# A change to a kernel

A Trainium2 kernel in Tile for eight cores. Each change is traced through the code before it is run; then its result is given, and at the end why.

## The inputs

From the reference program:

~~~python
kernel_name = 'mk_xattn_seq_d1_seqx_r4_088bf2'
~~~

The reference program's inputs, by name, type and shape, before any split over the cores:

~~~text
x: bfloat16 [8, 112, 320]
ctx_2048: bfloat16 [8, 375, 512]
fside_S_0: bfloat16 [112]
L0_xattn_W_q: bfloat16 [320, 320]
L0_xattn_W_k: bfloat16 [512, 320]
L0_xattn_W_v: bfloat16 [512, 320]
L0_xattn_W_k_ip: bfloat16 [512, 320]
L0_xattn_W_v_ip: bfloat16 [512, 320]
L0_xattn_W_out: bfloat16 [320, 320]
L0_xattn_b_out: bfloat16 [320]
~~~

## The kernel

This version passes the check below.

~~~python
import numpy as np
import ml_dtypes
from concourse import mybir
BF = mybir.dt.bfloat16
F32 = mybir.dt.float32
ACT = mybir.ActivationFunctionType
ALU = mybir.AluOpType
AX = mybir.AxisListType
ET = mybir.EngineType
S, C, T, E = 112, 320, 375, 512
H, DH, NT = 20, 16, 4
TX = T - NT
TP = 384
TCH = [(0, 128), (128, 128), (256, 115)]
TROW = [128, 128, 119]
COFF = [0, 128, 192]
CORES = ("core_a", "core_b", "hbm")
BANK = 2048
W4 = 4 * S
QP = W4 + 16
OP = 8 * S + 16
OCH = [(0, 0), (64, 64), (192, 0)]
G1H = 12
LO, HI = 1e-15, 1e15
IPLIM = 40.0
GC = 3 * H + H * NT
def input_shard_spec():
    return {"x": (CORES, None, None), "ctx_2048": (CORES, None, None)}
def _consts():
    m = np.zeros((128, 10), np.float32)
    p = np.arange(128)
    m[:, 0] = 0.25 * ((p // 16) % 2 == 0)
    m[:, 1] = 0.25 * ((p // 16) % 2 == 1)
    m[p, 2 + p // 16] = 1.0
    return m
def kernel(tc, ins, outs):
    nc = tc.nc
    x, ctx, fs = ins["x"], ins["ctx_2048"], ins["fside_S_0"]
    wq, wk, wv = ins["L0_xattn_W_q"], ins["L0_xattn_W_k"], ins["L0_xattn_W_v"]
    wki, wvi, wo, bo = (ins["L0_xattn_W_k_ip"], ins["L0_xattn_W_v_ip"],
                        ins["L0_xattn_W_out"], ins["L0_xattn_b_out"])
    out = outs[0]
    cst_d = nc.inline_tensor(_consts().astype(ml_dtypes.bfloat16), name="cst")
    V, A, P, M = nc.vector, nc.scalar, nc.gpsimd, nc.tensor
    with tc.sbuf_pool(name="sb", bufs=1) as sb, tc.psum_pool(name="ps", bufs=1) as ps:
        def st(shape, dt, name):
            return sb.tile(shape, dt, name=name)
        cnt = [0]
        def pt(bank, shape, dt=F32):
            cnt[0] += 1
            return ps.tile(shape, dt, name=f"ps{cnt[0]}", tag=f"ps{cnt[0]}", offset=bank * BANK)
        cst = st([128, 10], BF, "cst_s")
        hm = st([128, 2], F32, "hm")
        ident = st([128, 128], BF, "ident")
        cx = st([128, 3, E], BF, "cx")
        xs = st([S, C], BF, "xs")
        wqs = st([128, 3, C], BF, "wqs")
        wos = st([128, 3, C], BF, "wos")
        wks = st([128, 4, C], BF, "wks")
        wvs = st([128, 4, C], BF, "wvs")
        wkis = st([128, 4, C], BF, "wkis")
        wvis = st([128, 4, C], BF, "wvis")
        fss = st([S, 1], BF, "fss")
        bos = st([1, C], BF, "bos")
        warm = st([128, 512], BF, "warm")
        tiny = st([128, 1], F32, "tiny")
        textT = st([128, 4, TP], BF, "textT")
        xT = st([128, 3, S], BF, "xT")
        qB = st([128, 2, 3, S], BF, "qB")
        kT = st([128, 3, TP], BF, "kT")
        G = st([128, 3, TX], BF, "G")
        VA = st([128, 3, H, DH + 1 + NT], BF, "VA")
        ones = st([128, 128], BF, "ones")
        eall = st([128, 3, 3, OP], BF, "eall")
        pall = st([128, 5, 3, QP], BF, "pall")
        kB = st([128, 3, 32], BF, "kB")
        vB = st([128, 3, 80], BF, "vB")
        ipn = st([128, NT], F32, "ipn")
        ipr = st([128, NT], F32, "ipr")
        ipp = st([128, 2, 3, NT], F32, "ipp")
        tip = st([128, 3, NT], F32, "tip")
        gm = st([S, GC], BF, "gm")
        cl = st([S, H, 4], F32, "cl")
        bad = st([1, 1], mybir.dt.int32, "bad")
        ipsq = st([128, 4, NT], BF, "ipsq")
        cm = st([128, H], F32, "cm")
        ipa = st([S, H, NT], F32, "ipa")
        vw = [st([128, C], BF, f"vw{g}") for g in range(2)]
        txt = st([S, H, DH], BF, "txt")
        pip = [st([S, 128], BF, f"pip{g}") for g in range(2)]
        fsf = st([S, 1], F32, "fsf")
        txtT = st([128, 3, S], BF, "txtT")
        pipT = [st([128, S], BF, f"pipT{g}") for g in range(2)]
        mine = st([S, C], BF, "mine")
        r4 = lambda w: w[:, :].rearrange("(c p) f -> p c f", p=128)
        for i, q in ((0, nc.sync), (1, nc.scalar), (2, nc.sync)):
            n = TROW[i]
            q.dma_start(out=cx[0:n, i, :], in_=ctx[0, i * 128:i * 128 + n, :])
        nc.scalar.dma_start(out=wks[:], in_=r4(wk))
        nc.sync.dma_start(out=xs[:], in_=x[0])
        nc.sync.dma_start(out=cst[:], in_=cst_d[:, :])
        nc.sync.dma_start(out=wqs[:, 0:2, :], in_=wq[0:256, :].rearrange("(c p) f -> p c f", p=128))
        nc.sync.dma_start(out=wqs[64:128, 2, :], in_=wq[256:320, :])
        nc.sync.dma_start(out=wvs[:], in_=r4(wv))
        nc.sync.dma_start(out=wkis[:], in_=r4(wki))
        nc.sync.dma_start(out=wvis[:], in_=r4(wvi))
        nc.sync.dma_start(out=wos[:, 0, :], in_=wo[0:128, :])
        nc.sync.dma_start(out=wos[64:128, 1, :], in_=wo[128:192, :])
        nc.sync.dma_start(out=wos[:, 2, :], in_=wo[192:320, :])
        nc.sync.dma_start(out=fss[:], in_=fs[:].unsqueeze(1))
        nc.sync.dma_start(out=bos[:], in_=bo[:].unsqueeze(0))
        V.memset(warm[:], 0.0)
        V.memset(tiny[:], 1.0)
        P.memset(ident[:], 1.0)
        P.affine_select(ident[:], ident[:], pattern=[[-1, 128]], compare_op=ALU.is_equal, fill=0.0,
                        base=0, channel_multiplier=1)
        P.memset(textT[:, :, T:TP], 0.0)
        P.memset(wqs[0:64, 2, :], 0.0)
        P.memset(ones[:], 1.0)
        P.memset(cm[:], -0.5)
        P.tensor_copy(hm[:], cst[:, 0:2])
        P.memset(VA[:, :, :, DH:DH + 1], 1.0)
        P.memset(eall[:, 0:2, :, 8 * S:], 0.0)
        P.memset(eall[:, 2, :, W4:W4 + 16], 0.0)
        P.memset(vB[:], 0.0)
        P.memset(pall[:, :, :, W4:], 0.0)
        P.memset(wos[0:64, 1, :], 0.0)
        P.memset(pip[0][:], 0.0)
        P.memset(pip[1][:], 0.0)
        P.memset(vw[0][:], 0.0)
        P.memset(vw[1][:], 0.0)
        with tc.manual_schedule(engines={ET.PE, ET.Activation, ET.DVE}):
            A.preload_act_table_set("natural_log_exp_and_others")
            A.activation(tiny[:], tiny[:], ACT.Exp)
            wp = pt(7, [128, 512])
            for _ in range(5):
                M.matmul(wp[:], lhsT=warm[:, 0:128], rhs=warm[:], start=True, stop=True)
            for i in range(3):
                n = TROW[i]
                p = pt(i, [128, 4, 128], BF)
                for c in range(4):
                    M.transpose(p[:, c, 0:n], cx[0:n, i, c * 128:(c + 1) * 128], ident[0:n, 0:n])
                (A.copy if i == 1 else V.tensor_copy)(textT[:, :, i * 128:i * 128 + n], p[:, :, 0:n])
            M.matmul(wp[:], lhsT=warm[:, 0:128], rhs=warm[:], start=True, stop=True)
            def kt(j, b):
                p = pt(b, [128, TP])
                for c in range(4):
                    M.matmul(p[:], lhsT=wks[:, c, COFF[j]:COFF[j] + 128], rhs=textT[:, c, :], start=c == 0, stop=c == 3)
                A.copy(kT[:, j, :], p[:])
            def gram(i, b):
                o, n = TCH[i]
                p = pt(b, [128, T - o])
                for c in range(4):
                    M.matmul(p[0:n, :], lhsT=textT[:, c, o:o + n], rhs=textT[:, c, o:T], start=c == 0, stop=c == 3)
                V.tensor_copy(G[0:n, i, o:o + n], p[0:n, 0:n])
                V.tensor_copy(tip[0:n, i, :], p[0:n, TX - o:])
                if i < 2:
                    A.mul(G[0:n, i, o + n:TX], p[0:n, n:TX - o], 2.0)
            def ipnorm():
                n2p = pt(7, [128, NT])
                for c in range(4):
                    M.matmul(n2p[:], lhsT=ones[:], rhs=ipsq[:, c, :], start=c == 0, stop=c == 3)
                V.tensor_scalar(ipn[:], n2p[:], 1e-24, 4.0, ALU.max, ALU.mult)
                P.tensor_tensor(ipr[:], ipn[:], cm[:, 0:NT], ALU.pow)
            def rnd(o, i):
                r0 = 2 if o == 2 else 0
                nr = 4 - r0
                p = pt(r0, [128, nr, 512])
                for r in range(r0, 4):
                    M.matmul(p[:, r - r0, 0:2 * S].rearrange("p (e s) -> p e s", e=2), lhsT=kT[32 * r:32 * r + 32, o, i * 128:i * 128 + 128],
                             rhs=qB[32 * r:32 * r + 32, :, o, :], start=True, stop=True)
                n = TCH[i][1]
                A.activation(eall[0:n, o, i, 0:nr * 2 * S].rearrange("p (r f) -> p r f", r=nr), p[0:n, :, 0:2 * S], ACT.Exp)
            def vproj(i):
                o, n = TCH[i]
                p = pt(7, [128, C])
                for c in range(4):
                    M.matmul(p[0:n, :], lhsT=textT[:, c, o:o + n], rhs=wvs[:, c, :], start=c == 0, stop=c == 3)
                A.copy(VA[0:n, i, :, 0:DH], p[0:n, :].rearrange("p (h d) -> p h d", h=H))
                P.tensor_tensor(VA[0:n, i, :, DH + 1:], tip[0:n, i, :].unsqueeze(1).broadcast_to([n, H, NT]),
                                ipr[0:n, :].unsqueeze(1).broadcast_to([n, H, NT]), ALU.mult)
            def eT(q, i, n):
                b = (q % 2) * W4
                return eall[0:n, q // 2, i, b:b + W4]
            def y(q, jj):
                oj, nj = TCH[jj]
                p = pt(4 + jj, [128, W4])
                for i in range(jj + 1):
                    n = TCH[i][1]
                    M.matmul(p[0:nj, :], lhsT=G[0:n, i, oj:oj + nj], rhs=eT(q, i, n), start=i == 0, stop=i == jj)
                V.tensor_tensor(pall[0:nj, q, jj, 0:W4], eT(q, jj, nj), p[0:nj, :], ALU.mult)
            def av(q, a, a0):
                for h in range(4):
                    b = (q % 2) * W4 + h * S
                    for i in range(3):
                        n = TCH[i][1]
                        M.matmul(a[:, a0 + h, 0:21], lhsT=eall[0:n, q // 2, i, b:b + 128], rhs=VA[0:n, i, 4 * q + h, :], start=i == 0, stop=i == 2)
            def nn(q, a, a0, ii=(0, 1, 2)):
                for h in range(4):
                    for i in ii:
                        n = TCH[i][1]
                        M.matmul(a[:, a0 + h, 21:22], lhsT=pall[0:n, q, i, h * S:h * S + 128], rhs=ones[0:n, 0:1], start=i == 0, stop=i == 2)
            def ipproj():
                p = pt(7, [128, 2, 3, NT])
                for g, w in ((0, wkis), (1, wvis)):
                    for j in range(3):
                        o = OCH[j][0] if g else COFF[j]
                        for c in range(4):
                            M.matmul(p[:, g, j, :], lhsT=w[:, c, o:o + 128], rhs=textT[:, c, TX:T], start=c == 0, stop=c == 3)
                V.tensor_copy(ipp[:], p[:])
                for j in range(3):
                    for g in range(2):
                        lo = OCH[j][1] if g else 0
                        nh = (128 - lo) // 16
                        c0 = 4 * (OCH[j][0] + lo) // 16
                        d = vB[lo:128, j, c0:c0 + nh * NT] if g else kB[:, j, :]
                        h0 = 2 + lo // 16
                        P.tensor_tensor(
                            d.rearrange("p (h m) -> p h m", m=NT),
                            ipp[lo:128, g, j, :].unsqueeze(1).broadcast_to([128 - lo, nh, NT]),
                            cst[lo:128, h0:h0 + nh].unsqueeze(2).broadcast_to([128 - lo, nh, NT]), ALU.mult)
            def ipscore():
                p = pt(7, [S, H * NT])
                for j in range(3):
                    k0 = 16 if j == 2 else 0
                    for e in range(2):
                        M.matmul(p[:, 32 * j:32 * j + 32 - k0], lhsT=qB[:, e, j, :], rhs=kB[:, j, k0:], start=e == 0, stop=e == 1)
                V.tensor_copy(ipa[:].rearrange("p h m -> p (h m)"), p[:])
                V.tensor_scalar(cl[:], ipa[:], -IPLIM, IPLIM, ALU.max, ALU.min)
                V.tensor_tensor(gm[:, 3 * H:].rearrange("p (h m) -> p h m", m=NT), cl[:], ipa[:], ALU.is_equal)
            def vwmm(b):
                for g, (h0, nh) in enumerate(((0, G1H), (G1H, H - G1H))):
                    p = pt(b + g, [128, C])
                    for j in range(3):
                        M.matmul(p[0:nh * NT, :], lhsT=vB[:, j, h0 * NT:(h0 + nh) * NT], rhs=wos[:, j, :], start=j == 0, stop=j == 2)
                    A.copy(vw[g][0:nh * NT, :], p[0:nh * NT, :])
            class Grp:
                def __init__(self, g, h0, nh, a, tag=""):
                    self.g, self.h0, self.nh, self.a = g, h0, nh, a
                    t = lambda name, shape: st(shape, F32, f"{name}{g}{tag}")
                    self.D, self.D2, self.L, self.y, self.dn = (t(k, [S, nh]) for k in ("D", "D2", "L", "y", "dn"))
                    self.cl = t("cl", [S, nh, 2])
                    self.sm = t("sm", [S, nh, NT])
                def bc(self, v):
                    return v.unsqueeze(2).broadcast_to([S, self.nh, NT])
                def text(self):
                    V.tensor_copy(self.D[:], self.a[0:S, :, DH])
                    V.reciprocal(self.dn[:], self.D[:])
                    V.scalar_tensor_tensor(self.D2[:], self.D[:], 1e-24, self.D[:], ALU.mult, ALU.mult)
                    V.tensor_tensor(txt[:, self.h0:self.h0 + self.nh, :], self.a[0:S, :, 0:DH],
                                    self.dn[:].unsqueeze(2).broadcast_to([S, self.nh, DH]), ALU.mult)
                def rsq(self, h0, nh):
                    A.activation(self.L[:, h0:h0 + nh], self.a[0:S, h0:h0 + nh, 21], ACT.Ln)
                    A.activation(self.y[:, h0:h0 + nh], self.L[:, h0:h0 + nh], ACT.Exp, scale=-0.5)
                def good(self):
                    v = self.a[0:S, :, DH:22:21 - DH]
                    g = gm[:, 3 * self.h0:3 * (self.h0 + self.nh)].rearrange("p (h k) -> p h k", k=3)
                    V.tensor_scalar(self.cl[:], v, LO, HI, ALU.max, ALU.min)
                    V.tensor_tensor(g[:, :, 0:2], self.cl[:], v, ALU.is_equal)
                    V.tensor_tensor(g[:, :, 2], self.cl[:, :, 1], self.D2[:], ALU.is_ge)
                def sem(self):
                    V.tensor_tensor(self.sm[:], self.a[0:S, :, 17:21], self.bc(self.y[:]), ALU.mult)
                def add(self):
                    V.tensor_tensor(self.sm[:], self.sm[:], ipa[:, self.h0:self.h0 + self.nh, :], ALU.add)
                    A.activation(self.sm[:], self.sm[:], ACT.Exp)
                def tot(self):
                    V.tensor_reduce(self.dn[:], self.sm[:], AX.X, ALU.add)
                def inv(self):
                    V.reciprocal(self.dn[:], self.dn[:])
                def prob(self):
                    V.scalar_tensor_tensor(pip[self.g][:, 0:self.nh * NT].rearrange("p (h m) -> p h m", m=NT),
                                           self.sm[:], fsf[:, 0:1], self.bc(self.dn[:]), ALU.mult, ALU.mult)
            tf = txt[:].rearrange("p h d -> p (h d)")
            def res(po):
                for k in range(2):
                    f = slice(160 * k, 160 * k + 160)
                    M.matmul(po[k][:], lhsT=ident[0:S, 0:S], rhs=xs[:, f], start=True, stop=False)
                    M.matmul(po[k][:], lhsT=ones[0:1, 0:S], rhs=bos[:, f], start=False, stop=False)
            def acc(po, l, r, stop=False):
                for k in range(2):
                    M.matmul(po[k][:], lhsT=l, rhs=r[:, 160 * k:160 * k + 160], start=False, stop=stop)
            def outT(b, src, dst, eng):
                p = pt(b, [128, len(src), S], BF)
                for j, t in enumerate(src):
                    M.transpose(p[:, j, :], t, ident[0:S, 0:S])
                for j, t in enumerate(dst):
                    eng(t, p[:, j, :])
            V.tensor_tensor(ipsq[:], textT[:, :, TX:T], textT[:, :, TX:T], ALU.mult)
            kt(0, 4)
            p = pt(3, [128, 3, S], BF)
            for j in range(3):
                M.transpose(p[:, j, :], xs[:, COFF[j]:COFF[j] + 128], ident[0:S, 0:S])
            V.tensor_copy(xT[:], p[:])
            gram(2, 6)
            qp = pt(7, [128, 3, S])
            for j in range(3):
                for k in range(3):
                    M.matmul(qp[:, j, :], lhsT=wqs[:, k, COFF[j]:COFF[j] + 128], rhs=xT[:, k, :], start=k == 0, stop=k == 2)
            V.tensor_scalar(qB[:, 0], qp[:], hm[:, 0:1], None, ALU.mult)
            A.activation(qB[:, 1], qp[:], ACT.Copy, scale=hm[:, 1:2])
            gram(0, 5)
            rnd(0, 0)
            gram(1, 6)
            kt(1, 4)
            ipnorm()
            rnd(0, 1)
            kt(2, 5)
            vproj(0)
            rnd(0, 2)
            vproj(1)
            vproj(2)
            rnd(1, 0)
            y(0, 0), y(0, 1)
            ipproj()
            rnd(1, 1)
            y(0, 2)
            y(1, 0)
            rnd(1, 2)
            y(1, 1)
            ipscore()
            rnd(2, 0)
            y(1, 2)
            a1 = pt(7, [128, G1H, 22])
            av(0, a1, 0)
            nn(0, a1, 0)
            rnd(2, 1)
            y(2, 0), y(2, 1)
            rnd(2, 2)
            av(1, a1, 4)
            nn(1, a1, 4)
            y(2, 2)
            a2 = pt(0, [128, H - G1H, 22])
            av(3, a2, 0)
            y(3, 0), y(3, 1)
            av(2, a1, 8)
            nn(2, a1, 8)
            g1 = Grp(0, 0, G1H, a1)
            g2 = Grp(1, G1H, H - G1H, a2)
            g1.rsq(0, G1H)
            y(3, 2)
            g1.text()
            av(4, a2, 4)
            y(4, 0)
            g1.sem()
            g1.add()
            vwmm(1)
            y(4, 1)
            nn(3, a2, 0)
            g2.rsq(0, 4)
            g1.tot()
            g1.inv()
            y(4, 2)
            V.tensor_copy(fsf[:], fss[:])
            g1.prob()
            g1.good()
            outT(4, [tf[:, 0:128], pip[0][:]], [txtT[:, 0, :], pipT[0][:]], A.copy)
            nn(4, a2, 4)
            g2.rsq(4, 4)
            po = [pt(1 + k, [S, 160]) for k in range(2)]
            res(po)
            g2.sem()
            g2.text()
            g2.add()
            outT(5, [tf[:, 64:192], tf[:, 192:320]], [txtT[:, 1, :], txtT[:, 2, :]], A.copy)
            g2.good()
            acc(po, txtT[:, 0, :], wos[:, 0, :])
            acc(po, pipT[0][:], vw[0][:])
            g2.tot()
            g2.inv()
            fp = pt(6, [1, GC])
            M.matmul(fp[:], lhsT=ones[0:S, 0:1], rhs=gm[:], start=True, stop=True)
            for j in (1, 2):
                acc(po, txtT[:, j, :], wos[:, j, :])
            g2.prob()
            with nc.allow_low_precision(reason="small integer counts"):
                V.tensor_reduce(bad[:], fp[:], AX.X, ALU.add)
            outT(3, [pip[1][:]], [pipT[1][:]], V.tensor_copy)
            acc(po, pipT[1][:], vw[1][:], stop=True)
            A.copy(mine[:, 0:160], po[0][:])
            V.tensor_copy(mine[:, 160:320], po[1][:])
        every = st([S, 8, C], BF, "every")
        with tc.collective(replica_groups=[list(range(8))], shared_outs=[every[:]], sems=1) as cc:
            (recv,) = cc.sems
            cc.remote_dma_broadcast_einops(every[:], mine[:], remote_sem=recv, repeat="R p f -> S p R f")
            cc.wait_inc(recv, 16, acquire=[every[:]])
        nc.sync.dma_start(out=out.rearrange("b s c -> s b c"), in_=every[:])
~~~

## The check

Each version is built for the chip and then run in the instruction-level simulator with its race detector on. The run must end, and the outputs must be finite and agree with the reference within bounds. A version can fail by a data race, a semaphore race, a deadlock, NaN or inf, wrong values, a read of memory that it has not written, or a refusal by the build. The simulator fills memory that was never written with NaN and refuses most reads of bytes that still belong to an earlier tile. Tile gives a tile its slot at its first write; tiles of one tag take their slots in the order in which the code first writes them, while other ready work may be reordered; a deadlock over slots is found when the kernel is built.

## Change 1, to the kernel above

~~~diff
--- before.py
+++ after.py
@@ -1,6 +1,7 @@
 import numpy as np
 import ml_dtypes
 from concourse import mybir
+from concourse.libnrt import PhysicalAddress, get_dma_mask_from_physical, logical_to_physical_core_id
 BF = mybir.dt.bfloat16
 F32 = mybir.dt.float32
 ACT = mybir.ActivationFunctionType
@@ -171,12 +172,12 @@
                              rhs=qB[32 * r:32 * r + 32, :, o, :], start=True, stop=True)
                 n = TCH[i][1]
                 A.activation(eall[0:n, o, i, 0:nr * 2 * S].rearrange("p (r f) -> p r f", r=nr), p[0:n, :, 0:2 * S], ACT.Exp)
-            def vproj(i):
+            def vproj(i, b):
                 o, n = TCH[i]
-                p = pt(7, [128, C])
+                p = pt(b, [128, C])
                 for c in range(4):
                     M.matmul(p[0:n, :], lhsT=textT[:, c, o:o + n], rhs=wvs[:, c, :], start=c == 0, stop=c == 3)
-                A.copy(VA[0:n, i, :, 0:DH], p[0:n, :].rearrange("p (h d) -> p h d", h=H))
+                V.tensor_copy(VA[0:n, i, :, 0:DH], p[0:n, :].rearrange("p (h d) -> p h d", h=H))
                 P.tensor_tensor(VA[0:n, i, :, DH + 1:], tip[0:n, i, :].unsqueeze(1).broadcast_to([n, H, NT]),
                                 ipr[0:n, :].unsqueeze(1).broadcast_to([n, H, NT]), ALU.mult)
             def eT(q, i, n):
@@ -228,12 +229,12 @@
                 V.tensor_copy(ipa[:].rearrange("p h m -> p (h m)"), p[:])
                 V.tensor_scalar(cl[:], ipa[:], -IPLIM, IPLIM, ALU.max, ALU.min)
                 V.tensor_tensor(gm[:, 3 * H:].rearrange("p (h m) -> p h m", m=NT), cl[:], ipa[:], ALU.is_equal)
-            def vwmm(b):
-                for g, (h0, nh) in enumerate(((0, G1H), (G1H, H - G1H))):
-                    p = pt(b + g, [128, C])
-                    for j in range(3):
-                        M.matmul(p[0:nh * NT, :], lhsT=vB[:, j, h0 * NT:(h0 + nh) * NT], rhs=wos[:, j, :], start=j == 0, stop=j == 2)
-                    A.copy(vw[g][0:nh * NT, :], p[0:nh * NT, :])
+            def vwmm(g, b):
+                h0, nh = (0, G1H) if g == 0 else (G1H, H - G1H)
+                p = pt(b, [128, C])
+                for j in range(3):
+                    M.matmul(p[0:nh * NT, :], lhsT=vB[:, j, h0 * NT:(h0 + nh) * NT], rhs=wos[:, j, :], start=j == 0, stop=j == 2)
+                A.copy(vw[g][0:nh * NT, :], p[0:nh * NT, :])
             class Grp:
                 def __init__(self, g, h0, nh, a, tag=""):
                     self.g, self.h0, self.nh, self.a = g, h0, nh, a
@@ -243,10 +244,12 @@
                     self.sm = t("sm", [S, nh, NT])
                 def bc(self, v):
                     return v.unsqueeze(2).broadcast_to([S, self.nh, NT])
-                def text(self):
+                def dd(self):
                     V.tensor_copy(self.D[:], self.a[0:S, :, DH])
+                def rd(self):
                     V.reciprocal(self.dn[:], self.D[:])
                     V.scalar_tensor_tensor(self.D2[:], self.D[:], 1e-24, self.D[:], ALU.mult, ALU.mult)
+                def text(self):
                     V.tensor_tensor(txt[:, self.h0:self.h0 + self.nh, :], self.a[0:S, :, 0:DH],
                                     self.dn[:].unsqueeze(2).broadcast_to([S, self.nh, DH]), ALU.mult)
                 def rsq(self, h0, nh):
@@ -291,24 +294,28 @@
             for j in range(3):
                 M.transpose(p[:, j, :], xs[:, COFF[j]:COFF[j] + 128], ident[0:S, 0:S])
             V.tensor_copy(xT[:], p[:])
-            gram(2, 6)
-            qp = pt(7, [128, 3, S])
+            gram(2, 5)
+            q0 = pt(7, [128, S])
+            q1 = pt(6, [128, 2, S])
             for j in range(3):
                 for k in range(3):
-                    M.matmul(qp[:, j, :], lhsT=wqs[:, k, COFF[j]:COFF[j] + 128], rhs=xT[:, k, :], start=k == 0, stop=k == 2)
-            V.tensor_scalar(qB[:, 0], qp[:], hm[:, 0:1], None, ALU.mult)
-            A.activation(qB[:, 1], qp[:], ACT.Copy, scale=hm[:, 1:2])
-            gram(0, 5)
+                    M.matmul(q1[:, j - 1, :] if j else q0[:], lhsT=wqs[:, k, COFF[j]:COFF[j] + 128], rhs=xT[:, k, :],
+                             start=k == 0, stop=k == 2)
+            for e in range(2):
+                V.tensor_scalar(qB[:, e, 0, :], q0[:], hm[:, e:e + 1], None, ALU.mult)
+            gram(0, 4)
             rnd(0, 0)
-            gram(1, 6)
-            kt(1, 4)
+            for e in range(2):
+                A.activation(qB[:, e, 1:3, :], q1[:], ACT.Copy, scale=hm[:, e:e + 1])
+            gram(1, 7)
+            kt(1, 5)
+            rnd(0, 1)
+            kt(2, 6)
             ipnorm()
-            rnd(0, 1)
-            kt(2, 5)
-            vproj(0)
+            vproj(0, 4)
             rnd(0, 2)
-            vproj(1)
-            vproj(2)
+            vproj(1, 5)
+            vproj(2, 6)
             rnd(1, 0)
             y(0, 0), y(0, 1)
             ipproj()
@@ -338,29 +345,34 @@
             g2 = Grp(1, G1H, H - G1H, a2)
             g1.rsq(0, G1H)
             y(3, 2)
+            g1.dd()
+            g1.rd()
             g1.text()
             av(4, a2, 4)
             y(4, 0)
             g1.sem()
             g1.add()
-            vwmm(1)
             y(4, 1)
             nn(3, a2, 0)
             g2.rsq(0, 4)
             g1.tot()
             g1.inv()
             y(4, 2)
+            vwmm(0, 1)
             V.tensor_copy(fsf[:], fss[:])
             g1.prob()
             g1.good()
-            outT(4, [tf[:, 0:128], pip[0][:]], [txtT[:, 0, :], pipT[0][:]], A.copy)
+            g2.dd()
+            po = [pt(2 + k, [S, 160]) for k in range(2)]
+            res(po)
             nn(4, a2, 4)
             g2.rsq(4, 4)
-            po = [pt(1 + k, [S, 160]) for k in range(2)]
-            res(po)
+            vwmm(1, 1)
+            outT(4, [tf[:, 0:128], pip[0][:]], [txtT[:, 0, :], pipT[0][:]], A.copy)
             g2.sem()
+            g2.rd()
+            g2.add()
             g2.text()
-            g2.add()
             outT(5, [tf[:, 64:192], tf[:, 192:320]], [txtT[:, 1, :], txtT[:, 2, :]], A.copy)
             g2.good()
             acc(po, txtT[:, 0, :], wos[:, 0, :])
@@ -378,9 +390,20 @@
             acc(po, pipT[1][:], vw[1][:], stop=True)
             A.copy(mine[:, 0:160], po[0][:])
             V.tensor_copy(mine[:, 160:320], po[1][:])
-        every = st([S, 8, C], BF, "every")
+        every = st([S, 7, C], BF, "every")
+        P.memset(every[:], 0.0)
+        nc.scalar.dma_start(out=out[0], in_=mine[:])
         with tc.collective(replica_groups=[list(range(8))], shared_outs=[every[:]], sems=1) as cc:
             (recv,) = cc.sems
-            cc.remote_dma_broadcast_einops(every[:], mine[:], remote_sem=recv, repeat="R p f -> S p R f")
-            cc.wait_inc(recv, 16, acquire=[every[:]])
-        nc.sync.dma_start(out=out.rearrange("b s c -> s b c"), in_=every[:])
+            for arm in tc.SwitchCoreId([ET.Pool]):
+                me, node = arm.logical % 8, arm.node_id_4
+                phys = [logical_to_physical_core_id(arm.logical - me + r, node) for r in range(8)]
+                mask = [get_dma_mask_from_physical(f, phys[0]) for f in phys]
+                if me:
+                    root = PhysicalAddress.from_phys(phys[0], node_id=node)
+                    cc.remote_dma(every[:, me - 1, :], mine[:], remote_sem=recv, pid=root.pnc, routing_id=root.rid,
+                                  dma_engine_mask=mask[me])
+                else:
+                    cc.wait_entry_barrier(synchronizes=[every[:]])
+                    cc.wait_inc(recv, sum(m.bit_count() for m in mask[1:]), acquire=[every[:]])
+        nc.sync.dma_start(out=out[1:8].rearrange("b s c -> s b c"), in_=every[:])
~~~

### Trace

1. The diff in order.
- Import: adds `PhysicalAddress`, `get_dma_mask_from_physical`, `logical_to_physical_core_id`.
- `vproj(i, b)`: the bank becomes a parameter; the evacuation into `VA` moves from A to V.
- `vwmm(g, b)`: one group per call, one bank.
- `Grp.text` is split into `dd` (D), `rd` (dn, D2) and `text` (txt).
- Projections: `gram(2,5)`; `q0` in bank 7, `q1` in bank 6; `qB[:, e, 0, :]` on V, `qB[:, e, 1:3, :]` on A after `rnd(0,0)`; `gram(0,4)`, `gram(1,7)`, `kt(1,5)`, `kt(2,6)`, `vproj` in banks 4, 5, 6.
- Tail: `vwmm(0,1)`, `po` moved from banks 1, 2 to `pt(2 + k)`, `vwmm(1,1)`, new places for `dd`/`rd`/`text`.
- Output: `every` becomes [S,7,C] with a Pool memset; `out[0]` comes from `mine`; seven remote DMAs go to a root core in place of the broadcast.

2. `vproj`. V reads fp32 PSUM and writes bf16 SBUF. The Trainium skill's PSUM page allows VectorE to read PSUM, and the narrow-write trouble concerns PSUM outputs only. `p[0:n, :]` with C=320 is 1280 bytes, within one 2048-byte bank. Legal.

3. Does `q1` lose one group's bits to another's `start`? The loop runs j=0 into `q0` (bank 7), then j=1 with k=0..2 into `q1[:,0,:]`, then j=2 into `q1[:,1,:]`. The j=1 group is finished before j=2 sets its first flag. The skill's PSUM page says that flag clears bits and not data, so j=1's sums stay. `q1` is 2*112*4 = 896 bytes. Closed.

4. Who writes `qB` before each read? `rnd(0,0)` reads `qB[32r:32r+32, :, 0, :]`, written by the two V ops for e=0 and e=1 above it. `rnd(1,·)` and `ipscore` read slots 1 and 2, written by the two A ops after `rnd(0,0)`. Both scales are `hm[:, e:e+1]`, as before. All six [128,S] blocks are covered.

5. Front banks by hand.
- Bank 4: `kt(0)`, `gram(0)`, `vproj(0)`, `y(0,0)`.
- Bank 5: `gram(2)`, `kt(1)`, `vproj(1)`, `y(0,1)`.
- Bank 6: `q1`, `kt(2)`, `vproj(2)`, `y(0,2)`.
- Bank 7: `wp`, `q0`, `gram(1)`, `ipnorm`, `ipproj`, `ipscore`, `a1`.

Each earlier tile's last reader is written before the next tile's first writer: for example the A ops on `q1` precede `kt(2,6)`, and the V ops on `q0` precede `gram(1,7)`. `ipr` is made before `vproj(0,4)` uses it. These close by program order plus the dependency on the reader.

6. `Grp` split. For g1: `dd`, `rd`, `text` run consecutively, then `tot` reuses `dn` after `text`. For g2: `dd` reads column 16 of `a2`; heads 4..7 of `a2` come from `av(4, a2, 4)`, earlier. `rd` then `add` then `text`; `add` touches only `sm` and `ipa`, so `dn` still holds 1/D when `text` reads it, and `tot` overwrites it afterwards. `good` reads `D2` after `rd`. In order.

7. Tail, `vwmm`. `vwmm(0,1)` uses bank 1, last used by `rnd(1,2)`. `vwmm(1,1)` reuses bank 1 after the A copy of the first group. `vw[0]` and `vw[1]` are both written before their `acc`. Closed.

8. Tail, `po`. `po[0]` is bank 2 and `po[1]` is bank 3, each [112,160] fp32 = 640 bytes. `rnd(2,2)` used `pt(2, [128,2,512])`, banks 2 and 3, and its A read is long before. `res(po)` first writes both, so both take their slots there. Their last readers are the final lines: `A.copy(mine[:, 0:160], po[0][:])` and `V.tensor_copy(mine[:, 160:320], po[1][:])`.

9. Does another tile claim bank 2 or 3 while `po` lives? After `res(po)` come `vwmm(1,1)` (bank 1), `outT(4,…)`, `outT(5,…)`, `fp = pt(6, …)` and then `outT(3, [pip[1][:]], [pipT[1][:]], V.tensor_copy)`. That last line lies between the hunks at old lines 367..377 and new 379..389, eleven lines on both sides, so it is unchanged. Its tile is `pt(3, [128, 1, S], BF)`, at `offset=3 * BANK`, the bank of `po[1]`. In the old code `po` was in banks 1 and 2 and bank 3 was free.

10. The order there. The transpose into the bank-3 tile is that tile's first write, so it needs the slot. The slot belongs to `po[1]`, released only after all its accessors, the last being `V.tensor_copy(mine[:, 160:320], po[1][:])`. That copy needs `acc(po, pipT[1][:], vw[1][:], stop=True)`, which needs `pipT[1]`, which is copied from the tile waiting for the bank. PE is under `manual_schedule`, so it also keeps the transpose before that `acc`. The cycle is transpose → release of `po[1]` → V copy → `acc` → `pipT[1]` → transpose. No reordering breaks it, because it is made of data dependencies.

11. Could the two tiles simply coexist? Both sit at byte 0 of bank 3, with 640 and 224 bytes, so they overlap. If the write were let through, it would destroy `po[1]` columns and clear its bits (the skill's PSUM page says a 2-byte transpose overwrites and clears as `first_mm` does). Then the later read of `po[1]` would meet sums that lack the earlier products. The slot rule stops it earlier.

12. Collective, briefly. `every[:, me - 1, :]` has indices 0..6. The memset gives non-root cores finite data to store, and the root waits on the entry barrier and on the summed mask bits. How the peers' sends wait for the root's memset is inside the builder and not printed. On non-root cores `out[1:8]` holds zeros; which core's output is compared is not shown either.

13. Weighing. The bank-3 cycle is certain on every schedule and met at build. The collective's doubts come later and are only possible. The forecast is a slot deadlock at `outT(3, …)`; the lesser alternative is the overlapping write described in step 11.

Verdict before the run: it deadlocks (chance of passing: 4 in 100).

### Result

The version deadlocked.

~~~text
concourse.bass_interp.DeadlockException: Deadlock detected!
Tile ps53_656 (needed by I-657, InstMatmult from kernel.py::288) is waiting for a slot of tag 'ps53' (without tag= or offset=, a tile's tag is its name) of pool 'ps' (bufs=1); live tiles on the bytes of that tag's free slots: ps48_599.
If tiles on the same bytes must be live at the same time, give one of them other bytes, for example with offset= or a larger ring window.
Core 0, ins I-658, InstTensorCopy from kernel.py::290 deadlocked waiting for instruction I-657, InstMatmult from kernel.py::288 to complete in instruction I-658
Core 0, ins I-659, InstMatmult from kernel.py::284 deadlocked waiting for instruction I-658, InstTensorCopy from kernel.py::290 to complete in instruction I-659
Core 0, ins I-659, InstMatmult from kernel.py::284 deadlocked waiting for instruction I-657, InstMatmult from kernel.py::288 to start in instruction I-659
Core 0, ins I-660, InstMatmult from kernel.py::284 deadlocked waiting for instruction I-658, InstTensorCopy from kernel.py::290 to complete in instruction I-660
Core 0, ins I-660, InstMatmult from kernel.py::284 deadlocked waiting for instruction I-659, InstMatmult from kernel.py::284 to start in instruction I-660
Core 0, ins I-661, InstTensorCopy from kernel.py::391 deadlocked waiting for instruction I-659, InstMatmult from kernel.py::284 to complete in instruction I-661
Core 0, ins I-662, InstTensorCopy from kernel.py::392 deadlocked waiting for instruction I-660, InstMatmult from kernel.py::284 to complete in instruction I-662
Core 0, ins I-662, InstTensorCopy from kernel.py::392 deadlocked waiting for instruction I-658, InstTensorCopy from kernel.py::290 to start in instruction I-662
Core 0, ins I-666, InstDMACopy from kernel.py::395 deadlocked waiting for instruction I-661, InstTensorCopy from kernel.py::391 to complete in instruction I-666
Core 0, ins I-666, InstDMACopy from kernel.py::395 deadlocked waiting for instruction I-662, InstTensorCopy from 
~~~

## Trying a fix

Steps 9 and 10 found it: ps53 is the `outT(3, ...)` tile and ps48_599 is `po[1]`, five `pt` calls earlier; I-657 to I-662 run from that transpose to the two `mine` copies. The transpose needs a bank outside `po`; bank 1 is finished after `vwmm(1,1)`.

~~~diff
--- before.py
+++ after.py
@@ -387,5 +387,5 @@
             with nc.allow_low_precision(reason="small integer counts"):
                 V.tensor_reduce(bad[:], fp[:], AX.X, ALU.add)
-            outT(3, [pip[1][:]], [pipT[1][:]], V.tensor_copy)
+            outT(1, [pip[1][:]], [pipT[1][:]], V.tensor_copy)
             acc(po, pipT[1][:], vw[1][:], stop=True)
             A.copy(mine[:, 0:160], po[0][:])
~~~

Bank 1 last holds the second `vwmm` tile, whose only reader, the A copy into `vw[1]`, precedes this transpose and depends on nothing after it. The new tile fills 224 bytes and no accumulation group is open there; with the `vwmm` tile released before it, the cycle is gone. Banks 2 and 3 stay with `po`. The remaining risk is the collective, which the deadlock may have hidden: the entry barrier and the summed mask count. Chance of passing: 80 in 100.

The patched version passed the check.

The run confirms that with the transpose in bank 1 the build orders every instruction and the outputs agree, in the simulator, not on a chip. The collective passed as the change wrote it. The patch cures the fault and gives up no part of the change: the transpose only follows the earlier copy into `vw[1]`. Bank 4 looks like another place, since its last tile is copied out earlier, but no run tested it.

## Why change 1 failed

The rule that decides the case, shown by the message, is that a tile cannot be written while another tile is live on its bytes. `po[1]` stays live up to its copy into `mine`, and the `outT(3, ...)` tile has to be written before that copy can run. Before the change `po` sat in banks 1 and 2, which left bank 3 free for that transpose.

On a chip. The build stops while the instructions are being ordered, so no program exists and nothing reaches a chip.

The trace in hindsight. Steps 8 to 10 decided it: `po[1]` in bank 3, the unchanged `outT(3, ...)`, and the loop through `pipT[1]`. The last sentence of step 10 gives a wrong reason: the transpose's wait for the release of `po[1]` is a slot dependency, not a data dependency. No reordering removes it because Tile keeps the first writes of overlapping tiles in program order, and `po[1]` is written first. Step 4 also misnames the readers of `qB`: `rnd(1,·)` reads slot 1 only, `rnd(2,·)` reads slot 2, and `ipscore` reads all three; all of these come after the writes, so its conclusion stands.

Step 12 left the collective open. The patched version passes with that collective unchanged, which settles its ordering and values for the simulator only.

To carry over. When long-lived accumulators move to other PSUM banks, check every later fixed-bank tile, unchanged lines included, that is written before the accumulators' last read, above all one that feeds those accumulators.
